# A change to a kernel

A Trainium2 kernel in raw Bass for eight cores. Each change is traced through the code before it is run; then its result is given, and at the end why.

## The inputs

From the reference program:

~~~python
kernel_name = 'mk_prb_d2_jaxref_r8_9e3bfd'
~~~

The reference program's inputs, by name, type and shape, before any split over the cores:

~~~text
L0_attn_x: float32 [2, 1024, 512]
L0_attn_Wq: float32 [512, 16, 32]
L0_attn_bq: float32 [16, 32]
L0_attn_Wk: float32 [512, 16, 8]
L0_attn_bk: float32 [16, 8]
L0_attn_Wv: float32 [512, 16, 8]
L0_attn_bv: float32 [16, 8]
L0_ffn_W: float32 [512, 512]
L0_ffn_b: float32 [512]
L0_ffn_A: float32 [64, 512]
L0_ffn_B: float32 [512, 64]
L0_ffn_gate_w: float32 [4, 512]
L0_ffn_gate_b: float32 [4]
L1_attn_wq: float32 [512, 512]
L1_attn_wk: float32 [512, 512]
L1_attn_wv: float32 [512, 512]
L1_attn_wo: float32 [512, 512]
L1_ffn_A: float32 [4, 16, 512]
L1_ffn_B: float32 [4, 512, 16]
L1_ffn_Wr: float32 [4, 512]
~~~

## The kernel

This version passes the check below. Parts that the changes do not touch are left out, as marked.

~~~python
from contextlib import ExitStack
import concourse.bass as bass
import concourse.mybir as mybir
import numpy as np
F32 = mybir.dt.float32
F32R = mybir.dt.float32r
BF16 = mybir.dt.bfloat16
ALU = mybir.AluOpType
ACT = mybir.ActivationFunctionType
AX = mybir.AxisListType
CORES = 8
P = 128
EMB = 512
CH = EMB // P
BATCH, SEQ = 2, 1024
SHARE = CORES // BATCH
T = SEQ // P
OWN = (0, T // 2)
NQT = len(OWN)
QS = NQT * P
HEADS = 32
HD = EMB // HEADS
HKV = HEADS // 4
REP = HEADS // HKV
NQ = HD * HKV
# ... lines 26 to 29 left out
NEXP, LORA_R = 4, 16
# ... lines 31 to 33 left out
SM_SCALE = 1.0 / HD ** 0.5
HG = 4
GROUPS = HEADS // HG
GF = HG * HD
NPARTS = 3
NT = NPARTS * (NPARTS + 1) // 2
KR = NT * HD
MASKED = -1e30
ONES = float(np.uint32(0x3F803F80).view(np.float32))
# ... lines 43 to 56 stand in the diff
def stat_slot(t, n):
    return 2 * (n - 1) + t % 2
JOBS = [(t, qk) for t in range(T) for qk in ("k", "q") if qk == "k" or t in OWN]
def place(job, k):
    return k if JOBS[job][1] == "q" else NPARTS - 1 - k
def buffer_of(job):
# ... lines 63 to 107 stand in the diff
SECOND_EARLY = 2
def build(nc, x_d, wq0_d, w0r_d, biases_d, wff_d, lb0_d, wq_d, wk_d, wv_d, wo_d, w1m_d, lb1_d,
          cos_d, sin_d, mask_d, out_d):
    ctx = ExitStack()
    with ctx:
        def sb(name, shape, dt=F32):
            return ctx.enter_context(nc.sbuf_tensor(name, shape, dt))
        def sem(name):
            return ctx.enter_context(nc.semaphore(name))
        kparts_d = nc.dram_tensor("kparts", [2, CH, NPARTS, GF, SEQ], BF16, kind="Internal").ap()
        qparts_d = nc.dram_tensor("qparts", [2, CH, NPARTS, GF, QS], BF16, kind="Internal").ap()
        xs = sb("xs", [P, T, EMB])
        vpad = sb("vpad", [P, T, HEADS, OW])
# ... lines 121 to 127 left out
        ident = sb("ident", [P, P])
        identb = sb("identb", [P, P], BF16)
        negb = sb("negb", [P, P], BF16)
        negr = sb("negr", [P, P], F32R)
        stair = sb("stair", [P, HALF], BF16)
# ... lines 133 to 147 left out
        mx0, sm0, rc0 = sb("mx0", [P, HD]), sb("sm0", [P, HD]), sb("rc0", [P, HD])
# ... lines 149 to 153 left out
        part = [sb(f"part{n}", [P, CH, NPARTS, P], BF16) for n in range(2)]
        m_s = sb("m_s", [P, R1 + NEXP])
        mid1 = sb("mid1", [P, NQT, R1])
        ngm, gsum, grec = sb("ngm", [P, 1]), sb("gsum", [P, 1]), sb("grec", [P, 1])
# ... lines 158 to 169 stand in the diff
            pass
# ... lines 171 to 177 stand in the diff
            w0_p = [early.enter_context(nc.sbuf_tensor(f"w0_{n}", [P, CH, W0], F32R)) for n in ("hi", "lo")]
            wff_p = [early.enter_context(nc.sbuf_tensor(f"wff_{n}", [P, CH, EMB], F32R)) for n in ("hi", "lo")]
            wk_p = [early.enter_context(nc.sbuf_tensor(f"wk_{n}", [P, CH, EMB], F32R)) for n in ("hi", "lo")]
            wv_p = [early.enter_context(nc.sbuf_tensor(f"wv_{n}", [P, CH, EMB], F32R)) for n in ("hi", "lo")]
        with ExitStack() as later:
            late_stk = [(later.enter_context(nc.sbuf_tensor(f"q_stk{n}", [P, HG, QS], BF16)),
                         later.enter_context(nc.sbuf_tensor(f"k_stk{n}", [P, HG, SEQ], BF16))) for n in range(1, NSTK)]
            later.enter_context(nc.sbuf_tensor("unused", [P, 2 * CH * (W0 + EMB) - (NSTK - 1) * HG * (QS + SEQ) // 2], F32))
            wo_raw = later.enter_context(nc.sbuf_tensor("wo_raw", [P, CH, EMB], F32))
            wo_p = [later.enter_context(nc.sbuf_tensor(f"wo_{n}", [P, CH, EMB], F32R)) for n in ("hi", "lo")]
            on_p = [later.enter_context(nc.sbuf_tensor(f"on_{n}", [P, NQT, CH, P], F32R)) for n in ("hi", "lo")]
            midc_t = later.enter_context(nc.sbuf_tensor("midc_t", [R1, NQT, P], F32))
            outs = later.enter_context(nc.sbuf_tensor("outs", [P, NQT, EMB], F32))
        ctx.enter_context(nc.sbuf_tensor("early_weights", [P, 2 * CH * (W0 + 3 * EMB)], F32))
        with ExitStack() as later:
            q_stk0 = later.enter_context(nc.sbuf_tensor("q_stk0", [P, HG, QS], BF16))
            k_stk0 = later.enter_context(nc.sbuf_tensor("k_stk0", [P, HG, SEQ], BF16))
        raws = [sb("raws0", [P, CH, EMB]), raws1]
        with nc.sbuf_tensor("raw_v", [P, CH, EMB], F32) as raw_v:
            pass
        raw0 = sb("raw0", [P, CH, W0])
        stair_f = sb("stair_f", [P, HALF])
        q_stk = [q_stk0] + [q for q, _ in late_stk]
# ... lines 201 to 207 stand in the diff
        att_p = b_own[:, 256:256 + NQ].rearrange("p (d g) -> p d g", d=HD)
        lg1p, rank1, ge1, gate1 = (b_own[:, 384 + n * NEXP:384 + (n + 1) * NEXP] for n in range(4))
        gt1, eq1 = (b_own[:, 416 + n * 16:432 + n * 16].rearrange("p (m n) -> p m n", m=NEXP) for n in range(2))
        names = """memz consts bias_in lb0_in wk_in wv_in wq_in wo_in tab_in stair_in
# ... lines 212 to 218 left out
            ones_r pads_r s_full s_read pm_r nh_r nl_r x_full x_read sel_r pv_done po_r rs_r
            tc_full onh_r tc_sub onl_r mct_r y_full y_r y_out""".split()
        S = {n: sem(n) for n in names}
# ... lines 222 to 226 left out
        first_in = [sem(f"first_in{n}") for n in range(NSTK)]
        tile1_in = [sem(f"tile1_in{n}") for n in range(NSTK)]
        second_in = [sem(f"second_in{n}") for n in range(NSTK)]
        shift_in = [sem(f"shift_in{n}") for n in range(NSTK)]
# ... lines 231 to 234 left out
        def _(sp):
            sp.dma_start(xs[:, 0, :], x_t[0]).then_inc(x_in[0], 16)
            for c in range(CH):
                sp.dma_start(raws[0][:, c, :], wq0_d[c * P:(c + 1) * P]).then_inc(w0_in[c], 16)
                sp.dma_start(raw0[:, c, NQ:], w0r_d[c * P:(c + 1) * P]).then_inc(w0_in[c], 16)
# ... lines 240 to 248 left out
            sp.dma_start(raw_v[:, :, :], wv_d.rearrange(rows, p=P)).then_inc(S["wv_in"], 16)
            sp.dma_start(xs[:, 3, :], x_t[3]).then_inc(x_in[3], 16)
            sp.wait_ge(S["wk_r"], 1 + CH)
            sp.dma_start(raws[0][:, :, :], wq_d.rearrange(rows, p=P)).then_inc(S["wq_in"], 16)
            sp.dma_start(xs[:, 4, :], x_t[4]).then_inc(x_in[4], 16)
            sp.dma_start(cos_t[:, :, :], cos_d.rearrange("(t p) d -> p t d", p=P)).then_inc(S["tab_in"], 16)
            sp.dma_start(sin_t[:, :, :], sin_d.rearrange("(t p) d -> p t d", p=P)).then_inc(S["tab_in"], 16)
            sp.dma_start(w1m[:, :, :], w1m_d.rearrange(rows, p=P)).then_inc(S["tab_in"], 16)
            sp.dma_start(lb1[:, :], lb1_d).then_inc(S["tab_in"], 16)
            sp.wait_ge(S["wv_r"], 1 + CH)
            sp.dma_start(stair_f[:, :], mask_d).then_inc(S["stair_in"], 16)
            for t in range(5, T):
                sp.dma_start(xs[:, t, :], x_t[t]).then_inc(x_in[t], 16)
            def write_parts(n):
                t, qk = JOBS[n]
                sp.wait_ge(S["low_r"], n + 1)
# ... lines 265 to 268 left out
            def of_group(parts, u):
                return parts[u % 2, u // 2].rearrange("m (d h) s -> (m d) h s", h=HG)
            def load_queries(u, q0, q1, done):
                at = 0
                for n in range(NPARTS, 0, -1):
                    sp.dma_start(q_stk[u % NSTK][at:at + n * HD, :, q0:q1],
                                 of_group(qparts_d, u)[0:n * HD, :, q0:q1]).then_inc(done, 16)
                    at += n * HD
            def load_keys(u, k0, k1, done):
                at = 0
                for n in range(NPARTS, 0, -1):
                    sp.dma_start(k_stk[u % NSTK][at:at + n * HD, :, k0:k1],
# ... lines 281 to 299 stand in the diff
                    sp.wait_ge(S["wq_r"], 1)
                    sp.wait_ge(S["wq_done"], CH)
                    for u in range(NSTK):
                        if u == 1:
                            sp.wait_ge(S["p2_full"], T)
                        load_queries(u, 0, P, first_in[u])
                        load_keys(u, 0, HALF, first_in[u])
                elif n == JOBS.index((OWN[1], "q")) + 1:
# ... lines 308 to 328 stand in the diff
                sp.dma_start(out_d[i * P:(i + 1) * P, :], outs[:, i, :]).then_inc(S["y_out"], 16)
            sp.wait_ge(S["y_out"], 16 * NQT)
        @block.gpsimd
        def _(pool):
            g = nc.gpsimd
            g.memset(ident[:, :], 0.0).then_inc(S["memz"], 1)
            g.memset(identb[:, :], 0.0).then_inc(S["memz"], 1)
# ... lines 336 to 346 left out
            def rstd_of(t, n):
                pool.wait_ge(S[f"var{n}"], t + 1)
                after(pool, S[f"xn{n}_r"], t - 1)
                slot = stat_slot(t, n)
                g.tensor_tensor(rstd[:, slot], vare[:, slot], neg_half[:, :], ALU.pow).then_inc(S[f"rstd{n}"], 1)
                pool.wait_ge(S[f"rstd{n}"], t + 1)
                g.tensor_scalar(nmr[:, slot], agg[:, slot, 0:1], rstd[:, slot], -1.0, ALU.mult, ALU.mult).then_inc(S[f"nmr{n}"], 1)
# ... lines 354 to 377 left out
            def products_av(t, half):
# ... lines 379 to 384 left out
                g.tensor_tensor(prod_av[:, d:d + h], pe0[:, d:d + h].unsqueeze(2).broadcast_to([P, h, HKV, HD]),
                                val.unsqueeze(1).broadcast_to([P, h, HKV, HD]), ALU.mult).then_inc(S["pav_r"], 1)
            rstd_of(0, 1)
            g.memset(vpad[:, :, :, HD:], 0.0).then_inc(S["ones_r"], 1)
            pool.wait_ge(S["ones_r"], 1)
            g.memset(vpad[:, :, :, HD:HD + 1], 1.0).then_inc(S["ones_r"], 1)
            rstd_of(1, 1)
            for t in range(T):
# ... lines 393 to 405 left out
                elif 2 <= t < T - 2:
# ... lines 407 to 412 left out
            products_av(T - 1, 0)
            rstd_of(T - 2, 2)
            rstd_of(T - 1, 2)
# ... lines 416 to 429 stand in the diff
        def _(pe):
            te = nc.tensor
            def project(bank, xt, w, done, between={}, stop=True):
                n = bank.shape[-1]
                pairs = [(c, 0, k) for c in range(CH) for k in range(2)] + [(c, 1, 0) for c in range(CH)]
                for i, (c, a, k) in enumerate(pairs):
                    if i == 2 * CH:
                        pe.wait_ge(S[done[1]], done[2])
                    if i in between:
                        between[i]()
                    last = te.matmul(bank, xt[a][:, c, :], w[k][:, c, 0:n], start=(i == 0),
                                     stop=(stop and i == len(pairs) - 1))
                last.then_inc(S[done[0]], 1)
            def turn(bank, src, done):
                for c in range(CH):
                    last = te.matmul(bank[:, c * P:(c + 1) * P], src[:, c * P:(c + 1) * P], ident[:, :],
                                     start=(c == 0), stop=(c == CH - 1), is_transpose=True)
                last.then_inc(S[done], 1)
            def take_off(bank, negative, high, done):
                te.matmul(bank.rearrange("p (c n) -> p c n", c=CH), negative[:, :], high, start=False, stop=True,
                          skip_group_check=True).then_inc(S[done], 1)
# ... lines 451 to 473 left out
            def project_v(r, between={}):
                if r == 0:
                    pe.wait_ge(S["wv_r"], 1 + CH)
                    pe.wait_ge(S["wq_done"], CH - 1)
                after(pe, S["v_r"], r)
                project(b_v, xn2_pair(r), wv_p, ("v_full", "xn2l_r", r + 1), between)
# ... lines 480 to 492 left out
            def turn_job(n):
                pe.wait_ge(S["roped_r"], n + 1)
                if n == len(JOBS) - 1:
                    pe.wait_ge(S["xn2l_r"], T)
                else:
                    after(pe, S["low_r"], n)
                after(pe, S["m_r"], sum(r + 2 < JOBS[n][0] + 3 for r in OWN))
                turn(bank_of(n), roped[n % 2], "kt_full")
            def sub_job(n, k):
                pe.wait_ge(S[("hi_r", "mid_r")[k]], n + 1)
                take_off(bank_of(n), negb, part[buffer_of(n)][:, :, place(n, k), :], ("hi_sub", "mid_sub")[k])
            def step(t):
# ... lines 505 to 543 left out
                if r in OWN:
# ... lines 545 to 552 left out
                    for c in range(CH):
                        for a in range(2):
                            last = te.matmul(b_kt[:, 0:R1 + NEXP], xn2_p[a][:, c, :].bitcast(F32), w1m[:, c, :],
                                             start=(c == 0 and a == 0), stop=(c == CH - 1 and a == 1))
                    last.then_inc(S["m_full"], 1)
# ... lines 558 to 560 left out
            project1(0, {2 * c: lambda c=c: pe.wait_ge(w0_low, c + 1) for c in range(CH)})
            for t in range(T):
                step(t)
# ... lines 564 to 628 stand in the diff
                bank = s_free(("TURN", i))
                for c in range(DONE_C):
                    te.matmul(bank[:, c * P:(c + 1) * P], on[:, i].rearrange("p h d -> p (h d)")[:, c * P:(c + 1) * P], ident[:, :],
                              start=(c == 0), stop=(c == DONE_C - 1), is_transpose=True, skip_group_check=True)
                te.matmul(bank[0:R1, DONE_C * P:(DONE_C + 1) * P], mid1[:, i, :], ident[:, :], start=False, stop=True,
                          is_transpose=True, skip_group_check=True).then_inc(S["s_full"], 1)
            def less_high(i):
                pe.wait_ge(S["onh_r"], i + 1)
                pe.wait_ge(S["mct_r"], i + 1)
                te.matmul(ps[:, 0, 0:DONE_C * P].rearrange("p (c n) -> p c n", c=DONE_C), negr[:, :], on_p[0][:, i, 0:DONE_C, :],
                          start=False, stop=True, skip_group_check=True).then_inc(S["tc_sub"], 1)
            def project_done(i, n):
                bank = ps[:, 1 + i, :]
                if n == 0:
                    pe.wait_ge(S["mct_r"], i + 1)
                    te.matmul(bank, midc_t[:, i, :], lb1[:, :], start=True, stop=False, skip_group_check=True)
# ... lines 645 to 647 left out
                if n == 2 * DONE_C + 1:
                    pe.wait_ge(S["s_read"], S_AT[("TURN", i)] + 1)
                a, c, k = (0, (n - 1) // 2, (n - 1) % 2) if n <= 2 * DONE_C else (1, n - 2 * DONE_C - 1, 0)
                te.matmul(bank, on_p[a][:, i, c, :], wo_p[k][:, c, :], start=False, stop=False, skip_group_check=True)
# ... lines 652 to 658 stand in the diff
            for name in ("midt_r", "qkv_r", "midm_r", "x1a_r"):
                pe.wait_ge(S[name], T)
            pe.wait_ge(S["stair_r"], 1)
            early_pieces(2)
            turn_job(q4)
            project_k(T - 2, {1: lambda: sub2(T - 2), 7: lambda: sub_job(q4, 0), 9: piece, 11: lambda: sub_job(q4, 1)})
            project_v(T - 2, {3: lambda: turn2(T - 1), 5: lambda: turn_job(k5), 9: lambda: sub_job(k5, 0)})
# ... lines 666 to 693 stand in the diff
                    less_high(u)
                else:
                    project_done(u, *n)
            pe.wait_ge(S["x_read"], len(X_AT))
            pe.wait_ge(S["s_read"], len(S_EVENTS))
            last_c = ps[:, S_RING, 0:QS]
            for i in range(NQT):
                last = te.matmul(last_c[:, i * P:(i + 1) * P], on[:, i].rearrange("p h d -> p (h d)")[:, DONE_C * P:], ident[:, :],
                                 start=(i == 0), stop=(i == NQT - 1), is_transpose=True, skip_group_check=True)
            last.then_inc(S["tc_full"], 1)
            pe.wait_ge(S["onh_r"], NQT + 1)
            te.matmul(last_c.rearrange("p (i n) -> p i n", i=NQT), negr[:, :], on_p[0][:, :, DONE_C, :], start=False, stop=True,
                      skip_group_check=True).then_inc(S["tc_sub"], 1)
            for i in range(NQT):
                for k in range(2):
                    te.matmul(ps[:, 1 + i, :], on_p[0][:, i, DONE_C, :], wo_p[k][:, DONE_C, :], start=False, stop=False,
                              skip_group_check=True)
            pe.wait_ge(S["onl_r"], 1)
            for i in range(NQT):
                te.matmul(ps[:, 1 + i, :], on_p[1][:, i, DONE_C, :], wo_p[0][:, DONE_C, :], start=False, stop=True,
                          skip_group_check=True).then_inc(S["y_full"], 1)
        @block.scalar
        def _(act):
            sc = nc.scalar
            def flat(x):
                return x.rearrange("p c n -> p (c n)")
            def pair1(t, low):
                act.wait_ge(S["t1_sub" if low else "t1_full"], t + 1)
                after(act, S["ff_done"], t)
                sc.copy(flat(xn1_p[low][:, :, :]), b_tr1).then_inc(S["xn1l_r" if low else "xn1h_r"], 1)
# ... lines 724 to 733 left out
            def rank_columns(t):
# ... lines 735 to 737 left out
                for n, hi in enumerate(RANKS):
                    last = sc.activation(midm[:, lo:hi], b_p1[:, 3 * NQ + lo:3 * NQ + hi], ACT.Copy,
                                         scale=1.0 if n == 0 else rmask[:, n - 1:n])
                    lo = hi
                last.then_inc(S["midm_r"], 1)
            def normal(t, n):
                act.wait_ge(S[f"nmr{n}"], t + 1)
                after(act, S[f"t{n}_full"], t)
                sc.activation((xn1 if n == 1 else xn2)[:, :], xs[:, t, :], ACT.Identity, bias=nmr[:, stat_slot(t, n)],
                              scale=rstd[:, stat_slot(t, n)]).then_inc(S[f"xn{n}_r"], 1)
            def job(n, k):
# ... lines 749 to 753 left out
                bank = b_tr2 if n == len(JOBS) - 1 else b_kt
# ... lines 755 to 835 left out
            for c in range(CH):
                act.wait_ge(wff_in[c], 16)
                sc.copy(high_ps[:, c, :], raws[1][:, c, :])
                sc.copy(wff_p[0][:, c, :], raws[1][:, c, :]).then_inc(S["wff_r"], 1)
# ... lines 840 to 843 left out
            for t in range(T):
                step(t)
                if t == 2:
                    act.wait_ge(S["stair_in"], 16)
                    sc.copy(stair[:, :], stair_f[:, :]).then_inc(S["stair_r"], 1)
            q4, k5, k6, k7 = range(len(JOBS) - 4, len(JOBS))
# ... lines 850 to 862 left out
            values(T - 2)
            for k in range(3):
                job(k6, k)
# ... lines 866 to 893 stand in the diff
            act.wait_ge(S["tc_sub"], NQT + 1)
            sc.copy(on_p[1][:, :, DONE_C, :], last_c).then_inc(S["onl_r"], 1)
        @block.vector
        def _(dve):
            v = nc.vector
            def stats(t, n):
                slot = stat_slot(t, n)
# ... lines 901 to 904 left out
                v.bn_stats(stat[:, slot, :], xs[:, t, :]).then_inc(S[f"stat{n}"], 1)
                dve.wait_ge(S[f"stat{n}"], t + 1)
                after(dve, S[f"nmr{n}"], t - 1)
                v.bn_aggr(agg[:, slot, :], stat[:, slot, :]).then_inc(S[f"agg{n}"], 1)
                dve.wait_ge(S[f"agg{n}"], t + 1)
                v.tensor_scalar(vare[:, slot], agg[:, slot, 1:2], EPS, None, ALU.add).then_inc(S[f"var{n}"], 1)
# ... lines 911 to 964 left out
            def rope(n):
                t, qk = JOBS[n]
                dve.wait_ge(S[qk + "_full"], (t if qk == "k" else OWN.index(t)) + 1)
                bank = b_tr2 if qk == "q" else b_own if t == T - 1 else b_k
# ... lines 969 to 972 left out
                src = bank.rearrange("p (g d) -> p g d", d=GF)
                s = ropes[:, 1, :].rearrange("p (g d) -> p g d", d=GF)
                for a, b in ((0, h), (h, 0)):
                    last = v.tensor_tensor(s[:, :, a:a + h], src[:, :, b:b + h],
# ... lines 977 to 1110 left out
            def low_of(t, c):
                if t < 3:
                    raw, pair, done = ((raws[0], wk_p, "wk_r"), (raw_v, wv_p, "wv_r"), (raws[0], wq_p, "wq_r"))[t]
                    bank = ps[:, 3 + c, :]
                    if t == 2:
                        dve.wait_ge(S["wq_ps"], c + 1)
                        bank, done = ps[:, 5 + c % 2, :], "wq_done"
                    else:
                        dve.wait_ge(S[done], 1)
                    v.tensor_tensor(pair[1][:, c, :], raw[:, c, :], bank, ALU.subtract).then_inc(S[done], 1)
# ... lines 1121 to 1125 left out
            v.tensor_scalar(negr[:, :], ident[:, :], -1.0, None, ALU.mult).then_inc(S["consts"], 1)
            v.tensor_scalar(negb[:, :], ident[:, :], -1.0, None, ALU.mult).then_inc(S["consts"], 1)
            for c in range(CH + 1):
                if c < CH:
                    dve.wait_ge(w0_in[c], 32)
                    v.tensor_reduce(raw0[:, c, 0:NQ], raws[0][:, c, :].rearrange("p (f r) -> p f r", r=REP), AX.X,
# ... lines 1132 to 1136 left out
            v.tensor_reduce(bias0[:, 0:NQ], raw_bq.rearrange("p (f r) -> p f r", r=REP), AX.X, ALU.add).then_inc(S["wq_sum"], 1)
            dve.wait_ge(S["wq_sum"], CH + 1)
            routing(0)
            for c in range(CH):
                dve.wait_ge(S["wff_r"], c + 1)
# ... lines 1142 to 1185 stand in the diff
                dve.wait_ge(S["s_full"], S_AT[("TURN", i)] + 1)
                v.tensor_copy(midc_t[:, i, :], bank[0:R1, DONE_C * P:(DONE_C + 1) * P]).then_inc(S["mct_r"], 1)
                v.tensor_copy(on_p[0][:, i, 0:DONE_C, :], chunks).then_inc(S["onh_r"], 1)
                dve.wait_ge(S["tc_sub"], i + 1)
                v.tensor_copy(on_p[1][:, i, 0:DONE_C, :], chunks).then_inc(S["s_read"], 1)
# ... lines 1191 to 1197 stand in the diff
            sums(T - 1)
            rope(k5)
            dve.wait_ge(S["pe_r"], T)
            dve.wait_ge(S["att_r"], 2 * T - 2)
            val = qkv[:, (T - 1) % 3, 2 * NQ:].rearrange("p (g e) -> p g e", g=HKV)
            v.tensor_tensor(prod_av[:, h:], pe0[:, h:].unsqueeze(2).broadcast_to([P, h, HKV, HD]),
                            val.unsqueeze(1).broadcast_to([P, h, HKV, HD]), ALU.mult).then_inc(S["pav_last"], 1)
# ... lines 1205 to 1210 left out
            rope(k6)
            early_maxima(EARLY_AT[1])
            rope(k7)
            early_maxima(EARLY_AT[2])
# ... lines 1215 to 1226 stand in the diff
                dve.wait_ge(S["y_full"], i + 1)
                v.tensor_tensor(outs[:, i, :], xs[:, OWN[i], :], ps[:, 1 + i, :], ALU.add).then_inc(S["y_r"], 1)
def token_order(j):
    own = np.arange(j, SEQ, SHARE)
# ... lines 1231 to 1233 left out
def rope_tables(order):
    theta = np.float32(1.0) / np.power(np.float32(10000.0), np.arange(0, HD, 2, dtype=np.float32) / np.float32(HD))
# ... lines 1236 to 1238 left out
def kernel(**inputs):
# ... lines 1240 to 1257 left out
    for c in range(CORES):
        order = orders[c]
        cos, sin = rope_tables(order)
        stair = np.where(order[None, :HALF] <= order[OWN[0] * P:(OWN[0] + 1) * P, None], np.float32(0), np.float32(MASKED))
# ... lines 1262 to 1265 left out
    args = [nc.dram_tensor(f"in_{k}", maps[0][f"in_{k}"].shape, F32, kind="ExternalInput").ap() for k in names]
    args.append(nc.dram_tensor("out", (QS, EMB), F32, kind="ExternalOutput").ap())
# ... lines 1268 to 1274 left out
~~~

## The check

Each version is built for the chip and then run in the instruction-level simulator with its race detector on. The run must end, and the outputs must be finite and agree with the reference within bounds. A version can fail by a data race, a semaphore race, a deadlock, NaN or inf, wrong values, a read of memory that it has not written, or a refusal by the build. The simulator fills memory that was never written with NaN and refuses most reads of bytes that still belong to an earlier tile.

## Change 1, to the kernel above

~~~diff
--- before.py
+++ after.py
@@ -43,14 +43,20 @@
 OW = 32
 NSTK = 4
 HALF = SEQ // 2
-PIECES = [(h, qt, kh) for qt, kh in ((0, 0), (1, 0), (1, 1)) for h in range(HG)]
-SECOND = 2 * HG
+UNITS = [(u, i) for i in range(2) for u in range(NSTK)] + [(u, i) for u in range(NSTK, GROUPS) for i in range(2)]
+UNIT_AT = {unit: n for n, unit in enumerate(UNITS)}
+def pieces(i):
+    return [(h, kh) for kh in range(i + 1) for h in range(HG)]
+def block_pairs(i):
+    return 2 * (i + 1)
 def others_before(kb):
     return kb % (T // 2) - (kb % (T // 2) > OWN[0])
 def first_query(kb):
-    return kb // (T // 2) * P + (0 if kb in OWN else others_before(kb) * P // (SHARE - 1) // 2 * 2)
+    return 0 if kb in OWN else others_before(kb) * P // (SHARE - 1) // 2 * 2
+def pair_from(i, p):
+    return first_query(2 * p) if p // 2 == i else 0
 def masked_to(kb):
-    return kb // (T // 2) * P + (P if kb in OWN else min(P, ((others_before(kb) + 1) * P + 1) // (SHARE - 1) + 1))
+    return P if kb in OWN else min(P, ((others_before(kb) + 1) * P + 1) // (SHARE - 1) + 1)
 def after(eng, sem, n):
     if n > 0:
         eng.wait_ge(sem, n)
@@ -63,45 +69,64 @@
     return 2 if job == len(JOBS) - 1 else job % 2
 def parts_written(job):
     return 16 * 2 * (1 + sum(buffer_of(n) == buffer_of(job) for n in range(job)))
+def score_queue():
+    first = [("S", u, 0, n) for u in range(NSTK) for n in range(HG)]
+    first += [("S", u, 1, n) for u in range(2) for n in range(HG)]
+    first += [("S", u, 1, n) for u in range(2) for n in range(HG, 2 * HG)]
+    queue = first + [("S", u, i, n) for u, i in UNITS[NSTK + 2:] for n in range(len(pieces(i)))]
+    for u, i in UNITS:
+        at = queue.index(("S", u, i, len(pieces(i)) - 1)) + 1
+        queue.insert(min(at + (2 if UNIT_AT[u, i] else 4), len(queue)), ("SHIFT", u, i))
+    return queue
 def attention_plan():
-    ahead = [("S", u, n) for qt in range(NQT) for u in range(NSTK) for n in range(qt * HG, (qt + 1) * HG)][:EARLY]
-    queue = [("S", u, n) for u in range(GROUPS) for n in range(len(PIECES)) if ("S", u, n) not in ahead]
-    for u in range(GROUPS):
-        at = queue.index(("S", u, len(PIECES) - 1)) + 1
-        queue.insert(min(at + (2 if u else 0), len(queue)), ("SHIFT", u))
-    start, queue = queue[:START], queue[START:]
-    plan, given, rate = ahead + start, 0, len(queue) / ((GROUPS - 1) * T - T // 2)
+    queue = score_queue()
+    blocks = [(u, i, p) for u, i in UNITS for p in range(block_pairs(i))]
+    last_of = {(u, i): n for n, (u, i, p) in enumerate(blocks)}
+    def earliest(e):
+        if e[1] >= NSTK:
+            return last_of[e[1] - NSTK, 1] + 3
+        return LATE_AT if e[0] == "S" and e[2] == 1 and e[3] >= HG else 0
+    plan, queue = queue[:EARLY + START], queue[EARLY + START:]
     project = [("PROJ", i, n) for i in range(NQT) for n in range(1 + 3 * DONE_C)]
-    for x in range(GROUPS * T):
-        u, kb = divmod(x, T)
-        plan.append(("X", u, kb))
+    given, rate, out = 0, len(queue) / (PROJECT_AT[0] - 1), []
+    for x, e in enumerate(blocks):
+        assert ("SHIFT", *e[:2]) in plan, e
+        plan.append(("X", *e))
         if x > PROJECT_AT[-1]:
-            more = min(len(project), -(-len(project) // (GROUPS * T - x)))
+            more = min(len(project), -(-len(project) // (len(blocks) - x)))
             plan, project = plan + project[:more], project[more:]
-        if x % 2 and x >= LAG:
-            plan += [("PV", *divmod(x - n, T)) for n in (LAG, LAG - 1)]
-        if kb == LAG and u:
-            plan.append(("OUT", u - 1))
-        while given < min(len(queue), rate * (x + 1)) and x >= (queue[given][1] - NSTK + 1) * T + 2:
+        if out:
+            plan.append(out.pop())
+        if x >= LAG:
+            done = blocks[x - LAG]
+            plan.append(("PV", *done))
+            if last_of[done[:2]] == x - LAG:
+                out.append(("OUT", *done[:2]))
+        while given < min(len(queue), rate * (x + 1)) and x >= earliest(queue[given]):
             plan.append(queue[given])
             given += 1
         for i in range(NQT):
             if x == PROJECT_AT[i]:
-                assert given == len(queue)
+                assert given == len(queue), (given, len(queue))
                 plan.append(("TURN", i))
             elif x == PROJECT_AT[i] + 1:
                 plan.append(("LESS", i))
-    return plan + [("PV", GROUPS - 1, kb) for kb in range(T - LAG + 1, T)] + [("OUT", GROUPS - 1)]
-LAG = 3
-PROJECT_AT = ((GROUPS - 2) * T + 5, (GROUPS - 2) * T + 9)
+    for done in blocks[-LAG:]:
+        plan.append(("PV", *done))
+    return plan + out + [("OUT", *UNITS[-1])]
+LAG = 2
+LATE_AT = 6
+PROJECT_AT = (42, 44)
 DONE_C = CH - 1
-EARLY, START = NSTK * HG + 2 * HG, 10
+EARLY, START = 14, 6
 PLAN = attention_plan()
 S_EVENTS = [e for e in PLAN if e[0] in ("S", "SHIFT", "OUT", "TURN")]
 S_AT = {e: n for n, e in enumerate(S_EVENTS)}
 X_AT = {e: n for n, e in enumerate(e for e in PLAN if e[0] == "X")}
 S_RING, X_RING, P_RING = 3, 2, 4
 TAIL = S_AT[("TURN", 0)]
+def last_block(u, i):
+    return X_AT[("X", u, i, block_pairs(i) - 1)] + 1
 def s_bank(k):
     return k % S_RING if k < TAIL else 0
 EARLY_AT = (0, 5, EARLY - 5)
@@ -158,12 +183,12 @@
         eg1 = sb("eg1", [P, NEXP])
         eqm, cnt = (sb(n, [P, NEXP, NEXP]) for n in ("eqm", "cnt"))
         pmx = sb("pmx", [P, NSTK, HG, 3])
-        nshift = sb("nshift", [P, 2, HG, NQT], BF16)
-        shift_t = [sb(f"shift_t{n}", [2 * HG * NQT, P], BF16) for n in range(NSTK)]
-        rsum = sb("rsum", [P, NQT, HG])
+        nshift = sb("nshift", [P, 2, HG], BF16)
+        shift_t = [sb(f"shift_t{n}", [2 * HG, P], BF16) for n in range(NSTK)]
+        rsum = sb("rsum", [P, HG])
         with ExitStack() as later:
             masked = later.enter_context(nc.sbuf_tensor("masked", [P, 2, HALF], BF16))
-            po_s = later.enter_context(nc.sbuf_tensor("po_s", [P, QS], F32))
+            po_s = later.enter_context(nc.sbuf_tensor("po_s", [P, 2, P], F32))
             on = later.enter_context(nc.sbuf_tensor("on", [P, NQT, HEADS, HD], F32))
         prod_qk = sb("prod_qk", [P, HD, HD, HKV])
         with nc.sbuf_tensor("raws1", [P, CH, EMB], F32) as raws1:
@@ -171,7 +196,7 @@
         with nc.sbuf_tensor("part2", [P, CH, NPARTS, P], BF16) as part2:
             part.append(part2)
         prod_av = sb("prod_av", [P, HD, HKV, HD])
-        with nc.sbuf_tensor("probs", [P, P_RING, HG, QS], F32) as probs:
+        with nc.sbuf_tensor("probs", [P, P_RING, 2, HG, P], F32) as probs:
             pass
         wq_p = [sb("wq_hi", [P, CH, EMB], F32R), sb("wq_lo", [P, CH, EMB], F32R)]
         with ExitStack() as early:
@@ -201,7 +226,7 @@
         k_stk = [k_stk0] + [k for _, k in late_stk]
         ps = ctx.enter_context(nc.psum_tensor("ps", [P, 8, 512], F32))
         b_tr1, b_p1, b_p2, b_tr2, b_k, b_v, b_kt, b_own = (ps[:, n, :] for n in range(8))
-        po = ps[:, 7, 0:QS]
+        po = ps[:, 7, 0:P]
         high_ps = ps[:, 3:7, :].bitcast(F32R)
         lg0, pmax = b_p1[:, 3 * NQ + R0:W0], b_p1[:, W0:W0 + NG0]
         sc_p = b_own[:, 0:HD * HD].rearrange("p (d e) -> p d e", d=HD)
@@ -281,19 +306,21 @@
                                  of_group(kparts_d, u)[(NPARTS - n) * HD:, :, k0:k1]).then_inc(done, 16)
                     at += n * HD
             def load_again(u):
-                sp.wait_ge(S["x_full"], X_AT[("X", u - NSTK, T - 1)] + 1)
+                sp.wait_ge(S["x_full"], last_block(u - NSTK, 1))
                 load_queries(u, 0, QS, first_in[u % NSTK])
                 load_keys(u, 0, SEQ, first_in[u % NSTK])
-            def shift_rows(u):
-                slot = u % NSTK
-                sp.wait_ge(S["s_read"], S_AT[("SHIFT", u)] + 1)
+            def shift_rows(u, i):
+                slot = UNIT_AT[u, i] % NSTK
+                sp.wait_ge(S["s_read"], S_AT[("SHIFT", u, i)] + 1)
                 for n in range(2):
-                    sp.dma_start(q_stk[slot][KR + n:KR + n + 1, :, :].rearrange("p h s -> p (h s)"),
-                                 shift_t[slot][n * HG * NQT:(n + 1) * HG * NQT, :]).then_inc(shift_in[slot], 16)
+                    sp.dma_start(q_stk[u % NSTK][KR + n:KR + n + 1, :, i * P:(i + 1) * P],
+                                 shift_t[slot][n * HG:(n + 1) * HG, :].unsqueeze(0)).then_inc(shift_in[slot], 16)
             def written(*jobs):
                 for n in jobs:
                     sp.wait_ge(parts_out[buffer_of(n)], parts_written(n))
             for n in range(len(JOBS)):
+                if n == len(JOBS) - 1:
+                    shift_rows(*UNITS[0])
                 write_parts(n)
                 if n == JOBS.index((T // 2 - 1, "k")):
                     written(n - 1, n)
@@ -308,21 +335,23 @@
                     written(JOBS.index((OWN[1], "q")))
                     for u in range(SECOND_EARLY):
                         load_queries(u, P, QS, tile1_in[u])
+            shift_rows(*UNITS[1])
             written(*range(len(JOBS) - 3, len(JOBS)))
             for u in range(SECOND_EARLY):
                 load_keys(u, HALF, SEQ, second_in[u])
+                shift_rows(*UNITS[2 + u])
             for u in range(SECOND_EARLY, NSTK):
                 load_queries(u, P, QS, tile1_in[u])
             for e in PLAN:
-                if e[0] == "SHIFT":
-                    shift_rows(e[1])
+                if e[0] == "SHIFT" and UNIT_AT[e[1:]] >= NSTK:
+                    shift_rows(*e[1:])
                     u = SECOND_EARLY + e[1]
                     if u < NSTK:
                         load_keys(u, HALF, SEQ, second_in[u])
-                    if e[1] == 1:
+                    if e[1:] == (1, 1):
                         sp.wait_ge(S["v_full"], T)
                         sp.dma_start(wo_raw[:, :, :], wo_d.rearrange(rows, p=P)).then_inc(S["wo_in"], 16)
-                elif e[0] == "X" and e[2] == T - 1 and e[1] + NSTK < GROUPS:
+                elif e[0] == "X" and e[2:] == (1, block_pairs(1) - 1) and e[1] + NSTK < GROUPS:
                     load_again(e[1] + NSTK)
             for i in range(NQT):
                 sp.wait_ge(S["y_r"], i + 1)
@@ -416,14 +445,14 @@
             for n in range(1, NSTK):
                 ones_row(n)
             for n, e in enumerate(e for e in PLAN if e[0] == "X"):
-                kb = e[2]
-                if kb in OWN:
+                u, i, p = e[1:]
+                if p == 2 * i:
                     pool.wait_ge(S["x_read"], n + 1)
-                    diag = probs[:, n % P_RING, :, OWN.index(kb) * P:(OWN.index(kb) + 1) * P]
+                    diag = probs[:, n % P_RING, 0, :, :]
                     g.affine_select(out=diag, in_=diag, compare_op=ALU.is_ge, fill=0.0, base=0,
                                     pattern=[[0, HG], [1, P]], channel_multiplier=-1).then_inc(S["sel_r"], 1)
-                elif e[1] == 2 and kb % 4 in (1, 2):
-                    c = kb // 4 * 2 + kb % 4 - 1
+                elif p == 2 * i + 1 and u in (NSTK, NSTK + 1):
+                    c = (u - NSTK) * 2 + i
                     pool.wait_ge(S["wo_r"], c + 1)
                     g.tensor_tensor(wo_p[1][:, c, :], wo_raw[:, c, :], wo_p[0][:, c, :].bitcast(F32), ALU.subtract).then_inc(S["wo_low"], 1)
         @block.tensor
@@ -564,65 +593,66 @@
             def s_free(e):
                 after(pe, S["s_read"], S_AT[e] - S_RING + 1 if S_AT[e] < TAIL else S_AT[e])
                 return ps[:, s_bank(S_AT[e]), :]
-            def score_piece(u, n):
-                h, qt, kh = PIECES[n]
-                if n == 0:
+            def score_piece(u, i, n):
+                h, kh = pieces(i)[n]
+                if i == 0 and n == 0:
                     pe.wait_ge(first_in[u % NSTK], (u // NSTK + 1) * 16 * 2 * NPARTS)
-                elif u < NSTK and n == HG:
+                elif u < NSTK and i == 1 and n == 0:
                     pe.wait_ge(tile1_in[u], 16 * NPARTS)
-                elif u < NSTK and n == SECOND:
+                elif u < NSTK and i == 1 and n == HG:
                     pe.wait_ge(second_in[u], 16 * NPARTS)
-                bank = s_free(("S", u, n))
-                te.matmul(bank, q_stk[u % NSTK][0:KR, h, qt * P:(qt + 1) * P],
+                bank = s_free(("S", u, i, n))
+                te.matmul(bank, q_stk[u % NSTK][0:KR, h, i * P:(i + 1) * P],
                           k_stk[u % NSTK][0:KR, h, kh * HALF:(kh + 1) * HALF], start=True, stop=True).then_inc(S["s_full"], 1)
-            def shifts(u):
-                pe.wait_ge(S["nl_r"], u + 1)
-                bank = s_free(("SHIFT", u))
-                te.transpose(bank.bitcast(BF16)[0:2 * HG * NQT, 0:P], nshift[:, :, :, :].rearrange("p n h k -> p (n h k)"),
+            def shifts(u, i):
+                pe.wait_ge(S["nl_r"], UNIT_AT[u, i] + 1)
+                bank = s_free(("SHIFT", u, i))
+                te.transpose(bank.bitcast(BF16)[0:2 * HG, 0:P], nshift[:, :, :].rearrange("p n h -> p (n h)"),
                              identb[:, :]).then_inc(S["s_full"], 1)
             def x_view(n):
                 return ps[:, S_RING + n % X_RING * 2:S_RING + n % X_RING * 2 + 2, :]
-            def scores(u, kb):
-                n = X_AT[("X", u, kb)]
-                slot = u % NSTK
-                if kb == 0:
-                    pe.wait_ge(shift_in[slot], (u // NSTK + 1) * 32)
-                    if u < NSTK:
-                        pe.wait_ge(S["pads_r"], u + 1)
+            def scores(u, i, p):
+                n = X_AT[("X", u, i, p)]
+                slot, unit = u % NSTK, UNIT_AT[u, i]
+                if p == 0:
+                    pe.wait_ge(shift_in[unit % NSTK], (unit // NSTK + 1) * 32)
+                    if unit < NSTK:
+                        pe.wait_ge(S["pads_r"], unit + 1)
                 after(pe, S["x_read"], n - X_RING + 1)
-                q0, q1 = first_query(kb), masked_to(kb)
+                q0 = pair_from(i, p)
                 view = x_view(n)
-                stairs = kb not in OWN
-                k0 = (kb % (T // 2)) * P
                 for b in range(2):
-                    for j in range(2):
-                        last = te.matmul(view[:, b, j * 256 + q0:(j + 1) * 256], k_stk[slot][0:KR + 2, 2 * b + j, kb * P:(kb + 1) * P],
-                                         q_stk[slot][0:KR + 2, 2 * b + j, q0:QS], start=(j == 0), stop=(j == 1 and not stairs),
-                                         skip_group_check=True)
+                    kb = 2 * p + b
+                    stairs = kb // (T // 2) == i and kb not in OWN
+                    for j in range(HG):
+                        last = te.matmul(view[:, b, j * P + q0:(j + 1) * P], k_stk[slot][0:KR + 2, j, kb * P:(kb + 1) * P],
+                                         q_stk[slot][0:KR + 2, j, i * P + q0:(i + 1) * P], start=(j == 0),
+                                         stop=(j == HG - 1 and not stairs), skip_group_check=True)
                     if stairs:
-                        at = kb // (T // 2) * P
-                        last = te.matmul(view[:, b].rearrange("p (j q) -> p j q", j=2)[:, :, q0:q1], stair[:, k0:k0 + P],
-                                         identb[:, q0 - at:q1 - at].unsqueeze(1).broadcast_to([P, 2, q1 - q0]),
+                        q1, k0 = masked_to(kb), (kb % (T // 2)) * P
+                        last = te.matmul(view[:, b].rearrange("p (j q) -> p j q", j=HG)[:, :, q0:q1], stair[:, k0:k0 + P],
+                                         identb[:, q0:q1].unsqueeze(1).broadcast_to([P, HG, q1 - q0]),
                                          start=False, stop=True, skip_group_check=True)
                 last.then_inc(S["x_full"], 1)
-            def weighted(u, kb):
-                n = X_AT[("X", u, kb)]
-                if kb in OWN:
-                    pe.wait_ge(S["sel_r"], u * NQT + OWN.index(kb) + 1)
+            def weighted(u, i, p):
+                n, unit = X_AT[("X", u, i, p)], UNIT_AT[u, i]
+                if p == 2 * i:
+                    pe.wait_ge(S["sel_r"], unit + 1)
                 pe.wait_ge(S["x_read"], n + 1)
-                if kb == 0:
-                    after(pe, S["po_r"], u)
-                q0 = first_query(kb)
-                for j in range(HG):
-                    last = te.matmul(po[j * OW:(j + 1) * OW, q0:QS], vpad[:, kb, u * HG + j, :], probs[:, n % P_RING, j, q0:QS],
-                                     start=(kb == 0), stop=(kb == T - 1), tile_position=(0, j * OW))
+                if p == 0:
+                    after(pe, S["po_r"], unit)
+                q0 = pair_from(i, p)
+                for b in range(2):
+                    for j in range(HG):
+                        last = te.matmul(po[j * OW:(j + 1) * OW, q0:P], vpad[:, 2 * p + b, u * HG + j, :],
+                                         probs[:, n % P_RING, b, j, q0:P], start=(p == 0 and b == 0),
+                                         stop=(p == 2 * i + 1 and b == 1), tile_position=(0, j * OW))
                 last.then_inc(S["pv_done"], 1)
-            def turn_out(u):
-                pe.wait_ge(S["po_r"], u + 1)
-                bank = s_free(("OUT", u))
-                for i in range(NQT):
-                    last = te.transpose(bank[:, i * P:(i + 1) * P], po_s[:, i * P:(i + 1) * P], ident[:, :])
-                last.then_inc(S["s_full"], 1)
+            def turn_out(u, i):
+                unit = UNIT_AT[u, i]
+                pe.wait_ge(S["po_r"], unit + 1)
+                bank = s_free(("OUT", u, i))
+                te.transpose(bank[:, 0:P], po_s[:, unit % 2, :], ident[:, :]).then_inc(S["s_full"], 1)
             def turn_done(i):
                 if i == 0:
                     pe.wait_ge(S["mid1_r"], NQT)
@@ -652,7 +682,8 @@
             early = iter(PLAN[:EARLY])
             def early_pieces(n):
                 for _ in range(n):
-                    score_piece(*next(early)[1:])
+                    what, *e = next(early)
+                    (score_piece if what == "S" else shifts)(*e)
             def piece():
                 early_pieces(1)
             q4, k5, k6, k7 = range(len(JOBS) - 4, len(JOBS))
@@ -666,28 +697,27 @@
             project_k(T - 1, {1: lambda: sub2(T - 1), 3: lambda: sub_job(k5, 1), 5: piece, 6: lambda: turn_job(k6), 8: piece,
                               9: lambda: sub_job(k6, 0), 11: piece})
             piece()
-            project_v(T - 1, {1: lambda: sub_job(k6, 1), 4: piece, 8: lambda: turn_job(k7), 9: piece, 11: lambda: sub_job(k7, 0)})
-            early_pieces(2)
+            project_v(T - 1, {1: lambda: sub_job(k6, 1), 2: piece, 4: piece, 6: piece, 8: lambda: turn_job(k7), 9: piece, 10: piece,
+                                11: lambda: sub_job(k7, 0)})
+            early_pieces(1)
             sub_job(k7, 1)
-            early_pieces(2)
             for name in ("xn2l_r", "v_r"):
                 pe.wait_ge(S[name], T)
             for name in ("roped_r", "low_r"):
                 pe.wait_ge(S[name], len(JOBS))
             pe.wait_ge(S["m_r"], NQT)
             pe.wait_ge(S["ones_r"], 2)
-            early_pieces(EARLY - 13)
             for what, u, *n in PLAN[EARLY:]:
                 if what == "S":
                     score_piece(u, *n)
                 elif what == "SHIFT":
-                    shifts(u)
+                    shifts(u, *n)
                 elif what == "X":
                     scores(u, *n)
                 elif what == "PV":
                     weighted(u, *n)
                 elif what == "OUT":
-                    turn_out(u)
+                    turn_out(u, *n)
                 elif what == "TURN":
                     turn_done(u)
                 elif what == "LESS":
@@ -866,28 +896,30 @@
             for k in range(3):
                 job(k7, k)
             values(T - 1)
-            def exponentials(u, kb):
-                n = X_AT[("X", u, kb)]
+            def exponentials(u, i, p):
+                n = X_AT[("X", u, i, p)]
                 act.wait_ge(S["x_full"], n + 1)
                 after(act, S["pv_done"], n - P_RING + 1)
-                q0 = first_query(kb)
-                src = ps[:, S_RING + n % X_RING * 2:S_RING + n % X_RING * 2 + 2, :].rearrange("p b (j q) -> p (b j) q", j=2)[:, :, q0:QS]
-                sc.activation(probs[:, n % P_RING, :, q0:QS], src, ACT.Exp, scale=SM_SCALE).then_inc(S["x_read"], 1)
-            def read_out(u):
-                act.wait_ge(S["pv_done"], (u + 1) * T)
-                after(act, S["s_full"], S_AT[("OUT", u - 1)] + 1 if u else 0)
-                sc.copy(po_s[:, :], po).then_inc(S["po_r"], 1)
+                q0 = pair_from(i, p)
+                src = ps[:, S_RING + n % X_RING * 2:S_RING + n % X_RING * 2 + 2, :].rearrange("p b (j q) -> p (b j) q", j=HG)[:, :, q0:P]
+                sc.activation(probs[:, n % P_RING].rearrange("p b j q -> p (b j) q")[:, :, q0:P], src, ACT.Exp,
+                              scale=SM_SCALE).then_inc(S["x_read"], 1)
+            def read_out(u, i):
+                unit = UNIT_AT[u, i]
+                act.wait_ge(S["pv_done"], last_block(u, i))
+                after(act, S["s_full"], S_AT[("OUT", *UNITS[unit - 2])] + 1 if unit >= 2 else 0)
+                sc.copy(po_s[:, unit % 2, :], po).then_inc(S["po_r"], 1)
             act.wait_ge(S["q_full"], NQT)
             act.wait_ge(S["sub_r"], T)
             for e in PLAN:
                 if e[0] == "X":
-                    exponentials(e[1], e[2])
-                    if e[1] == 1 and e[2] >= T // 2:
-                        c = e[2] - T // 2
+                    exponentials(*e[1:])
+                    if e[1:3] == (NSTK - 1, 1):
+                        c = e[3]
                         act.wait_ge(S["wo_in"], 16)
                         sc.copy(wo_p[0][:, c, :], wo_raw[:, c, :]).then_inc(S["wo_r"], 1)
-                elif e[0] == "PV" and e[2] == T - 1:
-                    read_out(e[1])
+                elif e[0] == "PV" and e[3] == block_pairs(e[2]) - 1:
+                    read_out(*e[1:3])
             last_c = ps[:, S_RING, 0:QS].rearrange("p (i n) -> p i n", i=NQT)
             act.wait_ge(S["tc_full"], 1)
             sc.copy(on_p[0][:, :, DONE_C, :], last_c).then_inc(S["onh_r"], 1)
@@ -1142,44 +1174,46 @@
                 v.tensor_tensor(wff_p[1][:, c, :], raws[1][:, c, :], ps[:, 3 + c, :], ALU.subtract).then_inc(wff_low, 1)
             for t in range(T):
                 step(t)
-            def row_max(u, n):
-                h, qt, kh = PIECES[n]
-                k = S_AT[("S", u, n)]
+            def row_max(u, i, n):
+                h, kh = pieces(i)[n]
+                k = S_AT[("S", u, i, n)]
                 dve.wait_ge(S["s_full"], k + 1)
-                if n == 0:
-                    after(dve, S["nl_r"], u - NSTK + 1)
+                if n == 0 and u >= NSTK:
+                    dve.wait_ge(S["nl_r"], UNIT_AT[u - NSTK, i] + 1)
                 src = ps[:, s_bank(k), :]
-                col = pmx[:, u % NSTK, h, qt + kh:qt + kh + 1]
-                if qt == kh:
+                col = pmx[:, u % NSTK, h, i + kh:i + kh + 1]
+                if kh == i:
                     after(dve, S["s_read"], k - 1)
                     v.tensor_tensor_reduce(masked[:, k % 2, :], src, stair[:, :], 1.0, -3.0e38, ALU.add, ALU.max, col).then_inc(S["s_read"], 1)
                 else:
                     v.tensor_reduce(col, src, AX.X, ALU.max).then_inc(S["s_read"], 1)
-            def shift(u):
-                dve.wait_ge(S["s_read"], S_AT[("S", u, len(PIECES) - 1)] + 1)
-                v.tensor_tensor(pmx[:, u % NSTK, :, 1:2], pmx[:, u % NSTK, :, 1:2], pmx[:, u % NSTK, :, 2:3], ALU.max).then_inc(S["pm_r"], 1)
-                dve.wait_ge(S["pm_r"], u + 1)
-                after(dve, S["s_full"], S_AT[("SHIFT", u - 1)] + 1 if u else 0)
-                v.tensor_scalar(nshift[:, 0], pmx[:, u % NSTK, :, 0:NQT], -1.0, None, ALU.mult).then_inc(S["nh_r"], 1)
-                dve.wait_ge(S["nh_r"], u + 1)
-                v.scalar_tensor_tensor(out=nshift[:, 1], in0=pmx[:, u % NSTK, :, 0:NQT], scalar=-1.0, in1=nshift[:, 0],
+                if n == len(pieces(i)) - 1:
+                    shift(u, i)
+            def shift(u, i):
+                unit, col = UNIT_AT[u, i], pmx[:, u % NSTK, :, i]
+                dve.wait_ge(S["s_read"], S_AT[("S", u, i, len(pieces(i)) - 1)] + 1)
+                if i == 1:
+                    v.tensor_tensor(col, col, pmx[:, u % NSTK, :, 2], ALU.max).then_inc(S["pm_r"], 1)
+                    dve.wait_ge(S["pm_r"], u + 1)
+                after(dve, S["s_full"], S_AT[("SHIFT", *UNITS[unit - 1])] + 1 if unit else 0)
+                v.tensor_scalar(nshift[:, 0], col, -1.0, None, ALU.mult).then_inc(S["nh_r"], 1)
+                dve.wait_ge(S["nh_r"], unit + 1)
+                v.scalar_tensor_tensor(out=nshift[:, 1], in0=col, scalar=-1.0, in1=nshift[:, 0],
                                        op0=ALU.mult, op1=ALU.subtract).then_inc(S["nl_r"], 1)
-            def shift_copy(u):
-                k = S_AT[("SHIFT", u)]
+            def shift_copy(u, i):
+                k, unit = S_AT[("SHIFT", u, i)], UNIT_AT[u, i]
                 dve.wait_ge(S["s_full"], k + 1)
-                after(dve, shift_in[u % NSTK], u // NSTK * 32)
-                v.tensor_copy(shift_t[u % NSTK][:, :], ps[:, s_bank(k), :].bitcast(BF16)[0:2 * HG * NQT, 0:P]).then_inc(S["s_read"], 1)
-            def divide(u):
-                k = S_AT[("OUT", u)]
+                after(dve, shift_in[unit % NSTK], unit // NSTK * 32)
+                v.tensor_copy(shift_t[unit % NSTK][:, :], ps[:, s_bank(k), :].bitcast(BF16)[0:2 * HG, 0:P]).then_inc(S["s_read"], 1)
+            def divide(u, i):
+                k, unit = S_AT[("OUT", u, i)], UNIT_AT[u, i]
                 dve.wait_ge(S["s_full"], k + 1)
-                after(dve, S["s_read"], S_AT[("OUT", u - 1)] + 1 if u else 0)
-                src = ps[:, s_bank(k), 0:QS].rearrange("p (i h w) -> p i h w", i=NQT, h=HG)
-                v.reciprocal(rsum[:, :, :], src[:, :, :, HD]).then_inc(S["rs_r"], 1)
-                dve.wait_ge(S["rs_r"], u + 1)
-                for i in range(NQT):
-                    last = v.tensor_tensor(on[:, i, u * HG:(u + 1) * HG, :], src[:, i, :, 0:HD],
-                                           rsum[:, i, :].unsqueeze(2).broadcast_to([P, HG, HD]), ALU.mult)
-                last.then_inc(S["s_read"], 1)
+                after(dve, S["s_read"], S_AT[("OUT", *UNITS[unit - 1])] + 1 if unit else 0)
+                src = ps[:, s_bank(k), 0:P].rearrange("p (h w) -> p h w", h=HG)
+                v.reciprocal(rsum[:, :], src[:, :, HD]).then_inc(S["rs_r"], 1)
+                dve.wait_ge(S["rs_r"], unit + 1)
+                v.tensor_tensor(on[:, i, u * HG:(u + 1) * HG, :], src[:, :, 0:HD],
+                                rsum[:, :].unsqueeze(2).broadcast_to([P, HG, HD]), ALU.mult).then_inc(S["s_read"], 1)
             def split_done(i):
                 bank = ps[:, 0, :]
                 chunks = bank[:, 0:DONE_C * P].rearrange("p (c n) -> p c n", c=DONE_C)
@@ -1191,7 +1225,8 @@
             early = iter(PLAN[:EARLY])
             def early_maxima(n):
                 for _ in range(n):
-                    row_max(*next(early)[1:])
+                    what, *e = next(early)
+                    (row_max if what == "S" else shift_copy)(*e)
             k5, k6, k7 = range(len(JOBS) - 3, len(JOBS))
             h = HD // 2
             first_sum(T - 1)
@@ -1215,12 +1250,10 @@
             for what, u, *n in PLAN[EARLY:]:
                 if what == "S":
                     row_max(u, *n)
-                    if n[0] == len(PIECES) - 1:
-                        shift(u)
                 elif what == "SHIFT":
-                    shift_copy(u)
+                    shift_copy(u, *n)
                 elif what == "OUT":
-                    divide(u)
+                    divide(u, *n)
                 elif what == "TURN":
                     split_done(u)
             for i in range(NQT):
~~~

### Trace

1. The hunks in order.
- Constants: `UNITS`, `pieces`, `block_pairs`, `pair_from`; query offsets are now local to a tile.
- Plan: `score_queue`, `LAG=2`, `PROJECT_AT=(42,44)`, `EARLY, START = 14, 6`, `last_block`.
- SBUF: `nshift`, `shift_t` and `rsum` shrink, `po_s` gets two slots, `probs` is reshaped.
- PSUM: `po` is bank 7, columns 0:128.
- SP: `shift_rows(u, i)` is placed earlier, and its source has `unsqueeze(0)`.
- Pool: selects once per unit, and the `wo_low` trigger changes.
- PE: all attention functions change, as do the `piece` positions; `early_pieces(EARLY - 13)` is removed.
- ACT: `exponentials` and `read_out` go per unit.
- DVE: `shift` is called inside `row_max`; `early_maxima` dispatches S or SHIFT.

2. Queue head by hand.
- `first` starts with S(0,0,0..3), S(1,0,0..3), S(2,0,0..3), S(3,0,0..3).
- SHIFT(0,0) goes in at 4+4=8. SHIFT(1,0): S(1,0,3) is at 7, so 8+2=10.
- PLAN[0..13] is S0×4, S1×4, SHIFT(0,0), S(2,0,0), SHIFT(1,0), S(2,0,1), S(2,0,2), S(2,0,3).
- Index 14 is S(3,0,0), 15 is S(3,0,1), 16 is SHIFT(2,0).

3. Do the asserts hold?
- The queue has 96 S and 16 SHIFT, 112 entries; 92 remain after 20. There are 48 blocks and the rate is 92/41=2.24.
- SHIFT(0,1) sits at 34, 14 into the remainder. S(0,1,4) is held until x=6, where the limit of 15.7 lets 16 out, so it is planned before x=8.
- SHIFT(3,0) is 1 in and needed at x=6. SHIFT(7,0) is 84 in and needed before x=42; all 92 are out at x=40. Both asserts hold.

4. Are the masks right?
- For i=0, p=1, kb is 2 and 3; `first_query(2)`=42 and `masked_to(2)`=86, while kb 3 uses 42..128 with the stair. Key block 1 uses 0..44.
- In each bank j=0 has `start=True`. The other heads write disjoint columns whose bits are clear, and the stair matmul touches only written columns. The masking closes here.

5. The probabilities and `po`.
- Exponential n waits `pv_done` ≥ n-3, which matches a ring of 4.
- The select is on p=2i, b=0, that is kb 0 or 4, and `sel_r` reaches unit+1.
- The first PV of a unit waits `po_r` ≥ unit. ACT issues `read_out` after exponential x, and PE has already issued scores x, so there is no cycle. `po_s[:, unit % 2]` waits for OUT of unit-2.

6. SP order. `shift_rows(*UNITS[0])` waits `s_read` ≥ 9 before the last `write_parts`. The first key and query loads were issued earlier in the job loop, so events 0..8 need nothing behind this wait.

7. `shift_t[...].unsqueeze(0)` makes a [1,4,128] source whose second dimension steps partitions. The Trainium skill's DMA page warns that on the chip such an SBUF pattern is mis-addressed, since the partition comes from dim 0 only. It also says this form builds. How the simulator treats a leading dimension of size 1 is not settled by the printed lines, so this stays a separate risk.

8. Does PE issue every early entry? DVE takes `early_maxima(EARLY_AT[1])`=5 and `EARLY_AT[2]`=9, with `EARLY_AT[0]`=0: 14 in all. PE, in order:
- `early_pieces(2)`: 2.
- `project_k(T - 2)`, key 9: 3.
- `project_v(T - 2)`: none.
- `project_k(T - 1)`, keys 5, 8, 11: 6.
- `piece()`: 7.
- `project_v(T - 1)`, keys 2, 4, 6, 9, 10: 12.
- `early_pieces(1)`: 13.

9. Cross-check against the old code: 7, then keys 4 and 9 make 9, then two `early_pieces(2)` make 13, and `early_pieces(EARLY - 13)` supplied the other 11 of 24. The count of 13 therefore agrees with the passing code. The new code also issues 13, but EARLY is 14 and the line giving the remainder is gone. The loop `for what, u, *n in PLAN[EARLY:]` starts at index 14. Entry 13, S(2,0,3), is never issued on PE, and `s_full` stays one short from then on.

10. What happens first?
- PE writes event 14 to bank 2 and makes `s_full` 14.
- DVE's `row_max(2, 0, 3)` waits `s_full` ≥ 14, passes, and reads bank 13%3=1. That bank holds leftovers of events 7 and 10, already written and finite.
- Is it a race? PE's next write to bank 1 is event 16, with `s_read` ≥ 14, so this read comes before it. DVE event k now waits for PE event k+1, and PE event k+1 needs only DVE events up to k-2. The ring keeps moving, with no unordered access.

11. SHIFT(2,0) at 16 waits `nl_r` ≥ 3, which needs DVE event 13, released by PE event 14. It passes. Most units have two S entries between their last S and their SHIFT, so they pass likewise.

12. The last unit.
- `min(at + 2, len(queue))` puts SHIFT(7,1) at 111, directly after S(7,1,7) at 110. At x=39 the limit 89.8 lets 90 out; both entries fall in x=40, adjacent.
- PE `shifts(7, 1)` waits `nl_r` ≥ 16. That is incremented by `shift(7, 1)` after `row_max(7, 1, 7)`, whose wait is `s_full` ≥ k+1.
- PE has completed only k increments, and the next would be the SHIFT itself. Each engine waits for the other.

13. Were this passed, TURN(0) at k=TAIL waits `s_read` ≥ TAIL. This needs DVE event TAIL-1 with `s_full` ≥ TAIL, while PE has supplied TAIL-1. The same shortfall would stop it again.

14. Weighing. The missing early score is certain on every schedule. It first gives one unit a stale maximum, but outputs are compared only after the run ends, and the run is expected to stop near block 40 with PE on `nl_r` and DVE on `s_full`. The source pattern of step 7 could cause another failure only if the builder or simulator objects to it. The forecast is a deadlock.

Verdict before the run: it deadlocks (chance of passing: 3 in 100).

### Result

The version was refused by the build.

~~~text
ValueError: I-150: neuron-cc cannot compile the DMA traced at kernel.py:316. Its source access pattern on shift_t0 is [[1, 1], [128, 4], [1, 128]] ([step, count] in elements, after Bass reshaped it to match the other side), starting at element 0. Dim 0 has a step of 1, but dim 0 on SB visits partitions, which are 128 elements apart in this tensor. To stay inside one partition, make that partition dim 0 with a count of 1 and put the steps in later dims, for example tile[p : p + 1, :].rearrange("o (a b) -> o a b", b=...). To visit several partitions, step a multiple of 128 elements, or issue one DMA for each step of dim 0.
  line 1302, in kernel: r = run_bass_kernel_spmd(nc, maps, core_ids=list(range(CORES)))
~~~

## Trying a fix

Step 7 found this source pattern. In the message, step 1, count 1 is the axis added by `unsqueeze(0)`; [128, 4] is `HG` partition steps of `shift_t0`. Here each head's row gets its own DMA, with both waits counting eight completions. Step 9's missing early entry is mended too.

~~~diff
--- before.py
+++ after.py
@@ -314,6 +314,7 @@
                 sp.wait_ge(S["s_read"], S_AT[("SHIFT", u, i)] + 1)
                 for n in range(2):
-                    sp.dma_start(q_stk[u % NSTK][KR + n:KR + n + 1, :, i * P:(i + 1) * P],
-                                 shift_t[slot][n * HG:(n + 1) * HG, :].unsqueeze(0)).then_inc(shift_in[slot], 16)
+                    for h in range(HG):
+                        sp.dma_start(q_stk[u % NSTK][KR + n:KR + n + 1, h, i * P:(i + 1) * P],
+                                     shift_t[slot][n * HG + h:n * HG + h + 1, :]).then_inc(shift_in[slot], 16)
             def written(*jobs):
                 for n in jobs:
@@ -616,5 +617,5 @@
                 slot, unit = u % NSTK, UNIT_AT[u, i]
                 if p == 0:
-                    pe.wait_ge(shift_in[unit % NSTK], (unit // NSTK + 1) * 32)
+                    pe.wait_ge(shift_in[unit % NSTK], (unit // NSTK + 1) * 32 * HG)
                     if unit < NSTK:
                         pe.wait_ge(S["pads_r"], unit + 1)
@@ -708,4 +709,5 @@
             pe.wait_ge(S["m_r"], NQT)
             pe.wait_ge(S["ones_r"], 2)
+            early_pieces(EARLY - 13)
             for what, u, *n in PLAN[EARLY:]:
                 if what == "S":
@@ -1204,5 +1206,5 @@
                 k, unit = S_AT[("SHIFT", u, i)], UNIT_AT[u, i]
                 dve.wait_ge(S["s_full"], k + 1)
-                after(dve, shift_in[unit % NSTK], unit // NSTK * 32)
+                after(dve, shift_in[unit % NSTK], unit // NSTK * 32 * HG)
                 v.tensor_copy(shift_t[unit % NSTK][:, :], ps[:, s_bank(k), :].bitcast(BF16)[0:2 * HG, 0:P]).then_inc(S["s_read"], 1)
             def divide(u, i):
~~~

Both sides become one partition of 128 elements, so dim 0 no longer steps within a row. A unit adds 8 * 16 = 128 to its `shift_in`, the count both waits now use, up to 512. `early_pieces(EARLY - 13)` supplies entry 13, so `s_full` stays level and `shifts(7, 1)` can pass. The remaining risk is a fault in the new attention order that the refusal hid, perhaps against left-out lines; a pass is more likely than not. Chance of passing: 77 in 100.

The patched version passed the check.

The pass confirms that one DMA per head row is accepted by the build, and that the run ends with both waits scaled by `HG`. Restoring `early_pieces(EARLY - 13)` evens the count of early entries, but no run tested that hunk alone; nor was the patched version run on a chip. The patch cures the fault for the check. It keeps the change and gives up one multi-row DMA per row of `q_stk`, issuing eight instead of two per unit.

## Why change 1 failed

The rule comes from the message: dim 0 of an SBUF pattern visits partitions, so its step has to be a whole number of them. The Trainium skill's DMA page gives the same reason. Its example has whole partition steps in dim 0 too; this source has a step of 1 there, and that step is what the message refuses. Before the change the source was a plain slice, with partitions in dim 0.

The second fault, which the refusal hid, is one of counting: PE has to issue each of the `EARLY` entries before its loop over `PLAN[EARLY:]`, or `s_full` stays one behind the plan.

On a chip. The build refuses this version, so no program exists and nothing reaches a chip.

The trace in hindsight. Step 7 stood on the right line and let it go. It had the shape [1,4,128] and saw that the second dimension steps partitions, but the page's example also steps partitions in dim 0, while here dim 0 is the added axis with a step of 1. The trace never wrote out the steps. It left a "separate risk", and step 14 then ranked a runtime stop above a fault that the build meets first.

The recount of steps 8 to 13 holds: PE issues 2+1+3+1+5+1 = 13 early entries against `EARLY` = 14, and SHIFT(7,1) directly follows S(7,1,7), so PE would wait on `nl_r` ≥ 16 and DVE on `s_full`. That deadlock was not run, because the build stopped before it. The patched version does not have it: `early_pieces(EARLY - 13)` issues the fourteenth entry.

To carry over. When a change adds `unsqueeze(0)` or another leading dim to the SBUF side of a DMA, write out its [step, count] list and check that dim 0 still steps whole partitions and that no later dim with a count above 1 does. Settle such a legality question before ranking any runtime fault.
